# A change to a kernel

A Trainium2 kernel in raw Bass. Each change is traced through the code before it is run; then its result is given, and at the end why.

## The inputs

The reference program's inputs, by name, type and shape:

~~~text
x: float32 [32, 256, 128]
adj: float32 [32, 256, 256]
L0_gnn_w_se: float32 [3, 128]
L0_gnn_b_se: float32 [3]
L0_gnn_conv1_w: float32 [128, 128, 1]
L0_gnn_bn1_g: float32 [128]
L0_gnn_bn1_b: float32 [128]
L0_gnn_bn1_m: float32 [128]
L0_gnn_bn1_v: float32 [128]
L0_gnn_conv2_w: float32 [128, 128, 17]
L0_gnn_bn2_g: float32 [128]
L0_gnn_bn2_b: float32 [128]
L0_gnn_bn2_m: float32 [128]
L0_gnn_bn2_v: float32 [128]
L0_gnn_w_msg: float32 [128, 128]
L0_gnn_b_msg: float32 [128]
L0_gnn_w_ih: float32 [384, 256]
L0_gnn_b_ih: float32 [384]
L0_gnn_w_hh: float32 [384, 128]
L0_gnn_b_hh: float32 [384]
L0_ffn_gate_w: float32 [128, 16]
L0_ffn_gate_b: float32 [16]
L0_ffn_w1: float32 [16, 128, 256]
L0_ffn_w2: float32 [16, 128, 256]
L0_ffn_w3: float32 [16, 256, 128]
L1_gnn_W_t: float32 [128, 128]
L1_gnn_b_t: float32 [128]
L1_gnn_W_h: float32 [128, 128]
L1_gnn_theta: float32 [128, 128]
L1_ffn_gate_w: float32 [128, 8]
L1_ffn_gate_b: float32 [8]
L1_ffn_w1: float32 [8, 128, 512]
L1_ffn_b1: float32 [8, 512]
L1_ffn_w2: float32 [8, 512, 128]
L1_ffn_b2: float32 [8, 128]
L2_gnn_W_rel: float32 [128, 128]
L2_gnn_b_rel: float32 [128]
L2_gnn_W_root: float32 [128, 128]
L2_gnn_ln_gamma: float32 [128]
L2_gnn_ln_beta: float32 [128]
L2_ffn_W_fx: float32 [512, 128]
L2_ffn_b_fx: float32 [512]
L2_ffn_W_x: float32 [512, 128]
L2_ffn_b_x: float32 [512]
L2_ffn_W_slice: float32 [64, 64]
L2_ffn_b_slice: float32 [64]
L2_ffn_temperature: float32 [1, 8, 1, 1]
L2_ffn_hy_in_w: float32 [1168, 512]
L2_ffn_hy_conv_w: float32 [640, 3]
L2_ffn_hy_conv_b: float32 [640]
L2_ffn_hy_dt_bias: float32 [8]
L2_ffn_hy_A_log: float32 [8]
L2_ffn_hy_D: float32 [8]
L2_ffn_hy_fcD_w: float32 [8, 512]
L2_ffn_hy_norm_w: float32 [512]
L2_ffn_hy_out_w: float32 [512, 512]
L2_ffn_out_w: float32 [128, 512]
L2_ffn_out_b: float32 [128]
L3_gnn_Wq: float32 [128, 128]
L3_gnn_Wk: float32 [128, 128]
L3_gnn_Wv: float32 [128, 128]
L3_gnn_Wo: float32 [128, 128]
L3_gnn_bo: float32 [128]
L3_ffn_ln1_w: float32 [128]
L3_ffn_ln2_w: float32 [128]
L3_ffn_wq: float32 [128, 128]
L3_ffn_wk: float32 [64, 128]
L3_ffn_wv: float32 [64, 128]
L3_ffn_wo: float32 [128, 128]
L3_ffn_router_w: float32 [8, 128]
L3_ffn_w1: float32 [8, 341, 128]
L3_ffn_w2: float32 [8, 128, 341]
L3_ffn_w3: float32 [8, 341, 128]
~~~

## The kernel

This version passes the check below. Parts that the changes do not touch are left out, as marked.

~~~python
from contextlib import ExitStack
import numpy as np
import concourse.bass as bass
from concourse import mybir
F32 = mybir.dt.float32
F32R = mybir.dt.float32r
BF16 = mybir.dt.bfloat16
I32 = mybir.dt.int32
U32 = mybir.dt.uint32
ALU = mybir.AluOpType
ACT = mybir.ActivationFunctionType
AX = mybir.AxisListType
ds = bass.ds
P = 128
D = 128
# ... lines 16 to 22 left out
def every_turn(eng, body, count=TURNS, begin=1):
# ... lines 24 to 34 left out
class Layout:
    def __init__(self, **fields):
        self.at, self.cols = {}, 0
        for name, (rows, cols) in fields.items():
            self.at[name] = (self.cols, rows, cols)
            self.cols += cols
    def view(self, region, name):
        c, rows, cols = self.at[name]
        return region[0:rows, c:c + cols]
    def pack(self, arrays):
        out = np.zeros((P, self.cols), np.float32)
        for name, (c, rows, cols) in self.at.items():
            out[0:rows, c:c + cols] = np.reshape(arrays[name], (rows, cols))
        return out
LAYOUT = {}
# ... lines 50 to 55 left out
def begin_phase(nc, c, name, nxt):
    s = {k: c.sem(f"{name}_{k}") for k in ("merged", "var_eps", "rstd")}
    k = c.order.index(name)
    with nc.Block() as block:
        @block.sync
        def _(sp):
            if nxt:
                sp.dma_start(c.block[nxt], c.dram[nxt]).then_inc(c.w_ready[nxt], 16)
            sp.wait_ge(c.w_ready[name], 16)
# ... lines 65 to 72 left out
def rsqrt(v, c, sem):
    y, part = c.rstd, c.between
    then(v, v.tensor_scalar(part[:].bitcast(U32), c.var_eps[:].bitcast(U32), 1, None, ALU.logical_shift_right), sem, 1)
    then(v, v.tensor_scalar(y[:].bitcast(U32), part[:].bitcast(U32), -1.0, float(0x5F3759DF), ALU.mult, ALU.add), sem, 2)
    n = 2
    for _ in range(4):
        then(v, v.scalar_tensor_tensor(part[:], y[:], -0.5, y[:], ALU.mult, ALU.mult), sem, n + 1)
        then(v, v.tensor_tensor(part[:], part[:], c.var_eps[:], ALU.mult), sem, n + 2)
        then(v, v.scalar_tensor_tensor(y[:], part[:], 1.5, y[:], ALU.add, ALU.mult), sem, n + 3)
# ... lines 82 to 85 left out
        ins = v.tensor_scalar(h[:, k, :], c.src[:, t, :], c.rstd[:, ds(t, 1)], c.shift[:, ds(t, 1)],
                              ALU.mult, ALU.add)
# ... lines 88 to 92 left out
        ins = v.bn_stats(c.ST[:, ds(turn * TT + k, 1), :], c.xs[:, k, :])
# ... lines 94 to 107 left out
def wait_past(eng, sem, value):
    if not isinstance(value, int) or value > 0:
        eng.wait_ge(sem, value)
# ... lines 111 to 114 left out
def phase_gnn0(nc, c):
# ... lines 116 to 121 left out
    with ExitStack() as ctx:
        def sb(name, shape):
            return ctx.enter_context(nc.sbuf_tensor("g0_" + name, shape, F32))
        def sem(name):
            return c.sem("g0_" + name)
# ... lines 127 to 144 left out
        B = c.bank
# ... lines 146 to 162 left out
        with nc.Block() as block:
# ... lines 164 to 187 left out
            def _(v):
# ... lines 189 to 220 left out
                def turn(t, par, first, last):
                    second = isinstance(t, int) and t == 1
                    before = None if first else counted(v, t)
# ... lines 224 to 288 left out
            def _(a):
                def evac_hT(t, par):
                    a.wait_ge(hT_ps, t + 1)
                    a.activation(hT[par][:], B[0][:], ACT.Copy).then_inc(hT_ready, 1)
                a.wait_ge(consts, 2)
                evac_hT(0, 0)
                def turn(t, par, first, last):
# ... lines 296 to 309 left out
                    a.activation(sqT, B[4][0:3, :], ACT.Square, bias=w["b_se"]).then_inc(s_ready, 1)
# ... lines 311 to 320 left out
                    a.activation(nmp[:], B[3][:], ACT.Copy).then_inc(nmp_ready, 1)
                    a.wait_ge(xpre_ready, t + 1)
                    a.activation(xconv[:], q[:], ACT.Relu, bias=shift2).then_inc(xconv_ready, 1)
# ... lines 324 to 326 left out
                    a.activation(B[5][:], B[5][:], ACT.Tanh, bias=rz_half[:, 0:1], scale=0.5).then_inc(r_ready, 1)
                    a.wait_ge(z_ps, t + 1)
                    a.activation(B[6][:], B[6][:], ACT.Tanh, bias=rz_half[:, 1:2], scale=0.5).then_inc(z_ready, 1)
                    a.wait_ge(npre_ready, t + 1)
                    a.activation(B[7][:], e[:], ACT.Tanh, bias=w["b_ih"][:, 2:3]).then_inc(n_ready, 1)
# ... lines 332 to 336 left out
            def _(pe):
# ... lines 338 to 349 left out
                def turn(t, par, first, last):
# ... lines 351 to 408 left out
                    for gate, done in ((0, r_ps), (2, n_ps), (1, z_ps)):
                        mm(B[5 + gate][:], w_ih[:, 0, gate, :], xconv[:], start=False, stop=True).then_inc(done, 1)
                every_turn(pe, turn)
                to_tokens(TURNS - 1)
                route.tensor_rank(pe, TURNS - 2)
                route.tensor_hT(pe, TURNS - 1, 1)
                route.tensor_logits(pe, TURNS - 1)
                route.tensor_rank(pe, TURNS - 1)
class Experts:
    def __init__(self, count, hidden, top, gated, eps=0.0, capacity=None):
        self.count, self.hidden, self.top, self.gated = count, hidden, top, gated
        self.eps, self.capacity = eps, capacity
        self.chunks = -(-hidden // P)
        self.tiles = top * TILES + count
# ... lines 423 to 429 stand in the diff
    "ffn3": Experts(8, 341, 2, True, eps=1e-9),
}
FLT_MAX = 3.4028234e38
TOKENS = TILES * P
ROW = D + 4
REGION = 2 * TOKENS
NOWHERE = float(1 << 22)
def moe_fields(m):
# ... lines 438 to 444 stand in the diff
    w = {n: L.view(c.block[name], n) for n in L.at}
    r = c.moe
    moe_table(nc, c, name, m, w, r)
    moe_experts(nc, c, name, m, w, r)
    moe_combine(nc, c, name, m, w, r)
def moe_state(nc, c, name, m, r, ctx):
    def sb(n, shape, dt=F32):
        return ctx.enter_context(nc.sbuf_tensor(f"{name}_{n}", shape, dt))
    r.gate = [sb(f"gate{k}", [P, TILES]) for k in range(m.top)]
    r.used = sb("used", [P, m.count])
    r.ones, r.upto = sb("ones", [P, P]), sb("upto", [P, P])
    r.ones16, r.upto16 = sb("ones16", [P, P], BF16), sb("upto16", [P, P], BF16)
    r.experts, r.offsets = sb("experts", [1, m.tiles // 4], I32), sb("offsets", [1, m.tiles], I32)
    r.pad_at, r.pad = sb("pad_at", [1, m.count], I32), sb("pad", [P, ROW])
    r.tile_order = sb("tile_order", [P, m.tiles])
    r.padded = c.dma_sem[name, "padded", 0]
class Route:
    def __init__(self, nc, c, name, r, ctx, rows_bank, logits_bank, rank_bank, in_phase=True):
# ... lines 463 to 468 left out
        E = m.count
        def sb(n, shape, dt=F32):
            return ctx.enter_context(nc.sbuf_tensor(f"{name}_r_{n}", shape, dt))
        def sem(n):
            return c.sem(f"{name}_r_{n}")
# ... lines 474 to 503 left out
    def vector_begin(self, v):
        v.wait_ge(self.c.w_ready[self.name], 16)
        v.memset(self.r.used[:], 0.0)
        v.memset(self.r.pad[:], 0.0)
        for rows in self.h:
# ... lines 509 to 540 left out
    def vector_first(self, v, t, par, now):
        w = self.w
        v.wait_ge(self.logits_ps, now)
        if "gate_b" in w:
            v.tensor_tensor(self.left[:], self.of_tiles(self.logits_bank), self.experts_(w["gate_b"]), ALU.add).then_inc(self.logits_in, 1)
# ... lines 546 to 554 left out
        first = self.h[par][:, :, D + 1]
# ... lines 556 to 582 left out
    def vector_gates(self, v, t, now):
# ... lines 584 to 588 left out
        if m.top > 1:
# ... lines 590 to 598 left out
            v.tensor_tensor(r.gate[1][:, at], self.second[:], self.pair[:], ALU.mult).then_inc(self.routed, 1)
# ... lines 600 to 602 left out
    def vector_places(self, v, t, par, now):
# ... lines 604 to 611 left out
        if m.capacity:
# ... lines 613 to 618 left out
            v.tensor_tensor(r.gate[0][:, ds(t * TT, TT)], self.den[:], self.kept_f[:], ALU.mult).then_inc(self.routed, 1)
    def pool_begin(self, g):
        r = self.r
        g.memset(r.ones[:], 1.0)
        g.memset(r.upto[:], 1.0).then_inc(self.filled, 1)
        g.wait_ge(self.filled, 1)
        g.affine_select(out=r.upto[:], in_=r.upto[:], compare_op=ALU.is_ge, fill=0.0, base=0,
                        pattern=[[1, P]], channel_multiplier=-1).then_inc(self.filled, 1)
        g.wait_ge(self.filled, 2)
# ... lines 628 to 643 left out
        for par in range(2):
# ... lines 645 to 654 left out
    def scalar_hT(self, a, t):
        a.wait_ge(self.hT_ps, t + 1)
        wait_past(a, self.logits_ps, t)
        if "ln2" in self.w:
            a.activation(self.hT[:], self.rows_bank[:], ACT.Copy, scale=self.w["ln2"]).then_inc(self.hT_ready, 1)
        else:
            a.activation(self.hT[:], self.rows_bank[:], ACT.Copy).then_inc(self.hT_ready, 1)
# ... lines 662 to 681 left out
    def tensor_logits(self, pe, t):
        E = self.m.count
# ... lines 684 to 688 left out
    def tensor_rank(self, pe, t):
        E, r = self.m.count, self.r
# ... lines 691 to 700 left out
def moe_table(nc, c, name, m, w, r):
    E, B = m.count, c.bank
    with ExitStack() as ctx:
        def sb(n, shape, dt=F32):
            return ctx.enter_context(nc.sbuf_tensor(f"{name}_t_{n}", shape, dt))
        def sem(n):
            return c.sem(f"{name}_t_{n}")
        count, room = sb("count", [P, E]), sb("room", [P, E])
        count_i, whole_i = sb("count_i", [P, E], U32), sb("whole_i", [P, E], U32)
        ends = [sb(f"ends{i}", [P, E]) for i in range(2)]
        passed, part = (sb(n, [P, 2, E]) for n in ("passed", "part"))
        expert, number, first, limit, past, local = (sb(n, [P, 2]) for n in "expert number first limit past local".split())
        spread = sb("spread", [P, 4, P])
        packed = sb("packed", [1, m.tiles // 4])
        count_ps, spread_ready, row_ps, step, pads_ready = (sem(n) for n in "count_ps spread_ready row_ps step pads_ready".split())
# ... lines 716 to 719 left out
        with nc.Block() as block:
            @block.tensor
            def _(pe):
                pe.matmul(B[0][:, 0:E], r.ones[:], r.used[:], start=True, stop=True).then_inc(count_ps, 1)
# ... lines 724 to 728 left out
            def _(sp):
                sp.wait_ge(pads_ready, 1)
                for e in range(E):
                    at = sp.value_load(r.pad_at[0:1, e:e + 1], min_val=0, max_val=(E - 1) * REGION + TOKENS)
                    sp.dma_start(c.sorted_rows[ds(at, P), :], r.pad[:]).then_inc(r.padded, 16)
            @block.vector
            def _(v):
# ... lines 736 to 741 left out
                v.tensor_scalar(r.pad_at[:], B[0][0:1, 0:E], 1.0, None, ALU.add).then_inc(pads_ready, 1)
# ... lines 743 to 766 left out
                for k in range(4):
                    col = local if k < 2 else expert
                    ins = v.tensor_scalar(spread[:, k, :], c.ident[:], col[:, k % 2:k % 2 + 1], None, ALU.mult)
                ins.then_inc(spread_ready, 1)
                v.wait_ge(row_ps, 1)
                v.tensor_copy(r.offsets[:], B[1][0:1, 0:m.tiles])
                v.tensor_scalar(r.tile_order[:], B[1][:, 2 * P:2 * P + m.tiles], -1.0, float(E), ALU.mult, ALU.add)
                four = B[1][0:1, 2 * P:2 * P + m.tiles].rearrange("p (q k) -> p q k", k=4)
                done(v.tensor_copy(packed[:], four[:, :, 3]))
                for k in (2, 1, 0):
                    done(v.scalar_tensor_tensor(packed[:], packed[:], float(E), four[:, :, k], ALU.mult, ALU.add))
                v.tensor_copy(r.experts[:], packed[:])
def moe_experts(nc, c, name, m, w, r):
# ... lines 780 to 789 stand in the diff
        def sem(n):
            return c.sem(f"{name}_e_{n}")
        rows_in = [sb(f"rows_in{i}", [P, Q, ROW]) for i in range(2)]
        rows_out = [sb(f"rows_out{i}", [P, Q, D]) for i in range(2)]
# ... lines 794 to 815 stand in the diff
            @block.sync
            def _(sp):
                sp.wait_ge(r.padded, 16 * E)
                def load(q, par, first, last):
                    wait_past(sp, xT_ps, q - 1)
                    wait_past(sp, token_ready, q - 1)
                    for k in range(Q):
                        at = sp.value_load(r.offsets[0:1, ds(q * Q + k, 1)], min_val=0, max_val=(E - 1) * REGION + TOKENS)
                        sp.dma_start(rows_in[par][:, k, :], c.sorted_rows[ds(at, P), :]).then_inc(gathered[par], 16)
                every_turn(sp, load, QUADS)
            @block.gpsimd
# ... lines 827 to 833 stand in the diff
                                             rows_out[par][:, k, :], None).then_inc(scattered[par], 16)
                every_turn(g, scatter, QUADS)
                for par in range(2):
# ... lines 837 to 846 stand in the diff
                    now = counted(v, q + 1)
                    v.tensor_tensor(other[:], rows_in[par][:, :, D + 1], r.tile_order[:, at], ALU.not_equal).then_inc(other_ready, 1)
                    v.wait_ge(other_ready, now)
                    v.scalar_tensor_tensor(other[:], other[:], float(TOKENS), rows_in[par][:, :, D], ALU.mult, ALU.add).then_inc(token_ready, 1)
                    v.wait_ge(token_ready, now)
                    v.tensor_tensor(targets[:, at], other[:], w["spare"][:, at], ALU.min).then_inc(targets_set, 1)
                def results(q, par):
                    experts = [] if m.gated else quad_experts(v, q)
                    wait_past(v, scattered[par], 8 * Q * (q - par))
                    v.wait_ge(targets_set, q + 1)
                    v.tensor_scalar(scatter_at[par][:], targets[:, ds(q * Q, Q)], 0.0, None, ALU.add)
                    v.wait_ge(y_ps, (q + 1) * Q)
                    y = B[6 + par][:].rearrange("p (k d) -> p k d", k=Q)
                    if m.gated:
                        ins = v.tensor_copy(rows_out[par][:], y)
                    else:
                        b2 = w["b2"].rearrange("p (e d) -> p e d", e=E)
                        for k in range(Q):
# ... lines 865 to 886 stand in the diff
            def _(a):
                def evac_xT(q, par):
                    a.wait_ge(xT_ps, q + 1)
                    wait_past(a, h_ps, (q - 1) * Q)
                    if "ln2" in w:
# ... lines 892 to 918 stand in the diff
                    pe.wait_ge(gathered[par], 8 * Q * (q - par) + 16 * Q)
                    wait_past(pe, xT_ready, q)
# ... lines 921 to 955 stand in the diff
                def quad(q, par, first, last):
# ... lines 957 to 975 stand in the diff
        def sb(n, shape, dt=F32):
            return ctx.enter_context(nc.sbuf_tensor(f"{name}_c_{n}", shape, dt))
        def sem(n):
            return c.sem(f"{name}_c_{n}")
        y = [[sb(f"y{i}{k}", [P, TT, D]) for k in range(m.top)] for i in range(2)]
        loaded = [sem(f"loaded{i}") for i in range(2)]
        weighted, summed, used = sem("weighted"), sem("summed"), sem("used")
        if m.capacity:
            finite, instead, lowest = (sb(n, [P, TT, D]) for n in ("finite", "instead", "lowest"))
# ... lines 985 to 1037 left out
def phase_gnn1(nc, c):
# ... lines 1039 to 1041 left out
    B = c.bank
    with ExitStack() as ctx:
        def sb(n, shape, dt=F32):
            return ctx.enter_context(nc.sbuf_tensor(f"g1_{n}", shape, dt))
        def sem(n):
            return c.sem(f"g1_{n}")
# ... lines 1048 to 1050 left out
        one = sb("one", [P, 1])
# ... lines 1052 to 1067 left out
        with nc.Block() as block:
# ... lines 1069 to 1094 left out
            def _(v):
                v.memset(one[:], 1.0).then_inc(one_ready, 1)
# ... lines 1097 to 1115 left out
                def turn(t, par, first, last):
                    second = isinstance(t, int) and t == 1
                    if not first:
                        before = counted(v, t)
# ... lines 1120 to 1157 left out
            def _(a):
                def evac_hT(t, par):
                    a.wait_ge(hT_ps, t + 1)
                    a.activation(hT[par][:], B[0][:], ACT.Copy).then_inc(hT_ready, 1)
                def evac_het(t, par):
                    a.wait_ge(het_ps, t + 1)
                    a.activation(het[par][:], tiles4(B[3][:]), ACT.Copy).then_inc(het_ready, 1)
# ... lines 1165 to 1235 left out
def phase_gnn2(nc, c):
# ... lines 1237 to 1239 left out
    B = c.bank
    def wide(ap):
        return ap[:, None, :].broadcast_to([P, TT, D])
    with ExitStack() as ctx:
        def sb(n, shape, dt=F32):
            return ctx.enter_context(nc.sbuf_tensor(f"g2_{n}", shape, dt))
        def sem(n):
            return c.sem(f"g2_{n}")
        both = [sb(f"both{i}", [P, TT, D]) for i in range(2)]
# ... lines 1249 to 1258 left out
        with nc.Block() as block:
# ... lines 1260 to 1297 left out
            def _(a):
# ... lines 1299 to 1313 left out
                def turn(t, par, first, last):
                    a.wait_ge(hT_ps, t + 1)
                    a.activation(hT[par][:], B[4 * par][:], ACT.Copy).then_inc(hT_ready, 1)
# ... lines 1317 to 1319 left out
                    a.activation(aggT[par][:], B[4 * par + 1][:], ACT.Copy).then_inc(agg_ready, 1)
# ... lines 1321 to 1362 left out
def phase_ffn2(nc, c):
# ... lines 1364 to 1374 left out
    B = c.bank
# ... lines 1376 to 1381 left out
    with ExitStack() as ctx:
        def sb(n, shape, dt=F32):
            return ctx.enter_context(nc.sbuf_tensor(f"f2_{n}", shape, dt))
        def sem(n):
            return c.sem(f"f2_{n}")
# ... lines 1387 to 1425 left out
        with nc.Block() as block:
            @block.gpsimd
            def _(g):
                def turn(t, par, first, last):
                    rows_, now = ds(t * TT, TT), counted(g, t + 1)
                    g.wait_ge(c.w_ready["ffn2"], 16)
# ... lines 1432 to 1448 left out
            def _(v):
# ... lines 1450 to 1454 left out
                v.memset(ones[:], 1.0).then_inc(filled, 1)
# ... lines 1456 to 1458 left out
                v.wait_ge(filled, 1)
                then(v, v.tensor_scalar(ones[:], ones[:], last_row, None, ALU.mult), filled, 2)
                v.tensor_tensor(differ[:], c.ident[:], ones[:], ALU.subtract).then_inc(differ_ready, 1)
# ... lines 1462 to 1526 left out
                def turn(t, par, first, last):
# ... lines 1528 to 1564 left out
                    v.scalar_tensor_tensor(xT[:].rearrange("p k n -> p (k n)"), tx[:], 1.0, xc[:].rearrange("p k a s -> p (k a s)"),
                                           ALU.add, ALU.mult).then_inc(xT_ready, 1)
# ... lines 1567 to 1586 left out
                    v.wait_ge(y_ps, t + 1)
# ... lines 1588 to 1602 left out
            def _(a):
                a.activation(neg_a[:], w["a_log"], ACT.Exp).then_inc(a_exp, 1)
                def evac_hT(t):
                    a.wait_ge(hT_ps, t + 1)
                    a.activation(hT[:], B[0][:], ACT.Copy).then_inc(hT_ready, 1)
                def pooled_piece(t, g):
                    a.wait_ge(ph_ps, t * 2 + g + 1)
                    a.activation(pooled_h[:, g, :], B[4 + 2 * g][:], ACT.Copy).then_inc(ph_ready, 1)
# ... lines 1611 to 1616 left out
                def swT_piece(t, k):
                    a.wait_ge(swT_ps, t * TT + k + 1)
                    a.activation(swT[:, k], B[0][:].rearrange("p (j n) -> p j n", j=KC), ACT.Copy).then_inc(swT_ready, 1)
# ... lines 1620 to 1622 left out
                def tail_y(t):
                    a.wait_ge(yT_ps, t + 1)
                    a.activation(ygT[:].rearrange("p k n -> p (k n)"), B[1][:], ACT.Copy).then_inc(ygT_ready, 1)
# ... lines 1626 to 1632 left out
                def tail_p(t):
                    for g in range(2):
                        a.wait_ge(pm_ps, t * 2 + g + 1)
                        a.activation(pm[:, g].rearrange("p k d -> p (k d)"), B[1 - g][:], ACT.Copy).then_inc(pm_ready, 1)
                def turn(t, par, first, last):
# ... lines 1638 to 1653 left out
                    a.activation(xpad[:, :, :, TAPS2 - 1:], B[5][:].rearrange("p (k a s) -> p k a s", k=KC, a=2), ACT.Copy).then_inc(xpad_ready, 1)
                    a.wait_ge(bcd_ps, t + 1)
                    a.activation(bcpad[:, :, :, TAPS2 - 1:], B[6][0:NS2, 0:2 * P].rearrange("p (k a s) -> p k a s", k=2, a=2), ACT.Copy)
                    a.activation(dtr[:], B[6][:, 2 * P:2 * P + 2 * HEADS2], ACT.Copy).then_inc(bcd_ready, 1)
# ... lines 1658 to 1670 left out
                    a.activation(xtok[:], B[5][:], ACT.Copy).then_inc(xtok_ready, 1)
# ... lines 1672 to 1684 left out
            def _(pe):
# ... lines 1686 to 1756 left out
                def turn(t, par, first, last):
# ... lines 1758 to 1828 left out
                    ins.then_inc(y_ps, 1)
# ... lines 1830 to 1839 left out
def phase_gnn3(nc, c):
# ... lines 1841 to 1843 left out
    B = c.bank
    NH, VW, QUADS = 8, 32, 4
    MISC, T_BANK, PV, S = (B[0][:], (B[1][:], B[6][:]), B[7][:], [B[i][:] for i in range(2, 6)])
    with ExitStack() as ctx:
        def sb(n, shape, dt=F32):
            return ctx.enter_context(nc.sbuf_tensor(f"{name}_{n}", shape, dt))
        def sem(n):
            return c.sem(f"{name}_{n}")
# ... lines 1852 to 1871 left out
        with nc.Block() as block:
            @block.sync
            def _(sp):
                def load(t, par, first, last):
                    if not first:
                        wait_past(sp, pt_ready, (t - 1) * 4 * QUADS)
# ... lines 1878 to 1880 left out
            def _(g):
                def turn(t, par, first, last):
                    rows_, now = ds(t * TT, TT), counted(g, t + 1)
                    g.wait_ge(c.w_ready[name], 16)
# ... lines 1885 to 1889 left out
            def _(v):
                for one in vv:
                    v.memset(one[:, :, :, HD_G:], 0.0).then_inc(fill, 1)
                v.wait_ge(fill, 2)
                for one in vv:
                    v.memset(one[:, :, :, HD_G:HD_G + 1], 1.0).then_inc(fill, 1)
# ... lines 1896 to 1915 left out
                def norm_o(t, parity):
                    v.wait_ge(oT_ps, 2 * t + parity + 1)
                    part = MISC.rearrange("p (k i d) -> p k i d", k=TT, d=32)
                    v.reciprocal(rsum[:, parity, :, :], part[:, :, :, HD_G]).then_inc(rsum_ready, 1)
# ... lines 1920 to 1951 left out
            def _(a):
# ... lines 1953 to 1957 left out
                def evac_k(t, par):
                    a.wait_ge(k_ps, t + 1)
                    a.activation(kT[par][:], MISC, ACT.Copy).then_inc(k_ready, 1)
                def evac_v(t, par):
                    a.wait_ge(v_ps, t + 1)
                    a.activation(vv[par][:, :, :, 0:HD_G], MISC.rearrange("p (k i d) -> p k i d", k=TT, i=NH),
                                 ACT.Copy).then_inc(v_ready, 1)
                def exp(t, q):
                    n = t * QUADS + q
                    wait_past(a, pt_ps, 4 * (n - 1))
                    for j in range(4):
                        a.wait_ge(low_ready, 4 * n + j + 1)
                        for qt in range(2):
                            ins = a.activation(prob[q % 2][:, j, qt, :], S[j][:, qt * NODES:qt * NODES + NODES], ACT.Exp,
                                               bias=low[q % 2][:, j, qt:qt + 1], scale=-1.0)
                        ins.then_inc(exp_ready, 1)
                def evac_o(t, par, q):
# ... lines 1975 to 1979 left out
                    a.activation(oe[parity][:, g * NODES:(g + 1) * NODES], PV[:, 0:NODES], ACT.Copy).then_inc(oe_ready, 1)
                def evac_onT(t):
                    a.wait_ge(onT_ps, t + 1)
                    a.activation(onT[:], MISC, ACT.Copy).then_inc(onT_ready, 1)
# ... lines 1984 to 2020 left out
            def _(pe):
# ... lines 2022 to 2077 left out
                def outputs_T(t, parity, end=0):
                    pe.wait_ge(oe_ready, t * QUADS + 3 + parity)
# ... lines 2080 to 2140 left out
def phase_att3(nc, c):
# ... lines 2142 to 2144 left out
    NH, QUADS = 4, 2
# ... lines 2146 to 2151 left out
    with ExitStack() as ctx:
        def sb(n, shape, dt=F32):
            return ctx.enter_context(nc.sbuf_tensor(f"{name}_{n}", shape, dt))
        def sem(n):
            return c.sem(f"{name}_{n}")
# ... lines 2157 to 2181 left out
        with nc.Block() as block:
# ... lines 2183 to 2199 left out
            def _(v):
                var = c.MV[:, :, 1]
                v.wait_ge(c.w_ready[name], 16)
                v.tensor_copy(far16[:], w["far"])
                v.tensor_copy(ident16[:], c.ident[:]).then_inc(once, 1)
# ... lines 2205 to 2258 left out
                def turn(t, par, first, last):
                    two, three = counted(v, t - 1), counted(v, t - 2)
                    def T(q, j):
# ... lines 2262 to 2312 left out
            def _(a):
# ... lines 2314 to 2324 left out
                def evac_hT(t):
                    a.wait_ge(hT_ps, t + 1)
                    wait_past(a, v_ps, t)
                    a.activation(hT[:], M0, ACT.Copy, scale=w["ln1"]).then_inc(hT_ready, 1)
                def evac_v(t, par):
                    a.wait_ge(v_ps, t + 1)
                    a.activation(vv[par][:], M0.rearrange("p (k i d) -> p k i d", k=TT, i=NH), ACT.Copy).then_inc(v_ready, 1)
                def exp(t, par, q, j):
# ... lines 2333 to 2335 left out
                    for qt, (c0, keys) in enumerate(SPAN):
                        ins = a.activation(prob[q][:, j, c0:c0 + keys], S[j][:, c0:c0 + keys], ACT.Exp,
                                           bias=low[q][:, j, qt:qt + 1], scale=-1.0,
                                           accum_out=sums[par][:, 2 * q + qt, j:j + 1])
                    ins.then_inc(exp_ready, 1)
                def evac_T(t, par, q, j):
# ... lines 2342 to 2344 left out
                    a.activation(probT[q][:, j, :], T_BANK[:, 0:WIDTH], ACT.Copy).then_inc(pt_ready, 1)
                def evac_o(t, q):
                    a.wait_ge(pv_ps, t * QUADS + q + 1)
                    if q == 0:
                        wait_past(a, oT_ps, t)
                    a.activation(oe[:, q * NODES:(q + 1) * NODES], PV[:, 0:NODES], ACT.Copy).then_inc(oe_ready, 1)
                def evac_onT(t):
                    a.wait_ge(onT_ps, t + 1)
                    a.activation(onT[:], M0, ACT.Copy).then_inc(onT_ready, 1)
# ... lines 2354 to 2359 left out
                def turn(t, par, first, last):
                    def T(q, j):
# ... lines 2362 to 2405 left out
            def _(pe):
# ... lines 2407 to 2467 left out
                def outputs_T(t, end=False):
                    pe.wait_ge(oe_ready, (t + 1) * QUADS)
# ... lines 2470 to 2497 left out
                def turn(t, par, first, last):
                    def T(q, j):
# ... lines 2500 to 2554 left out
def program(nc, dram, order):
    with ExitStack() as ctx:
# ... lines 2557 to 2559 left out
        def sb(name, shape, dt=F32):
            return ctx.enter_context(nc.sbuf_tensor(name, shape, dt))
        c.sem = lambda name: ctx.enter_context(nc.semaphore(name))
# ... lines 2563 to 2567 left out
        c.ident = sb("ident", [P, P])
# ... lines 2569 to 2577 left out
        c.bank = [ctx.enter_context(nc.psum_tensor(f"bank{i}", [P, 512], F32)) for i in range(8)]
        c.dma_sem = {(name, n, i): c.sem(f"{name}_{n}{i}") for name in MOE for n in ("dispatched", "gathered", "scattered", "padded") for i in range(1 if n == "padded" else 2)}
        c.w_ready = {n: c.sem("w_ready_" + n) for n in order}
# ... lines 2581 to 2588 left out
        with nc.Block() as block:
            @block.sync
            def _(sp):
                sp.dma_start(c.block[order[0]], dram[order[0]]).then_inc(c.w_ready[order[0]], 16)
# ... lines 2593 to 2595 left out
            def _(g):
                g.memset(c.minus_half[:], -0.5)
                g.memset(c.tick[:], 0.0)
                g.memset(c.ident[:], 0.0).then_inc(zeroed, 1)
# ... lines 2600 to 2610 left out
        for k, name in enumerate(order):
# ... lines 2612 to 2618 left out
            with ExitStack() as phase:
                used = []
                def sem(n):
                    used.append(phase.enter_context(nc.semaphore(n)))
                    return used[-1]
# ... lines 2624 to 2626 left out
                with nc.Block() as block:
                    @block.gpsimd
                    def _(g):
                        for one in used:
                            g.sem_clear(one)
# ... lines 2632 to 2637 left out
def rows(a):
    return np.broadcast_to(np.reshape(a, (1, -1)), (P, np.size(a)))
def moe_numbers(m):
    lane = np.arange(P)[:, None]
    return dict(order=rows(m.count - np.arange(m.count)), base=rows(np.arange(m.count) * REGION - 1),
                tile_row=P * (lane + P * np.arange(2)), token=lane + P * np.arange(TILES),
                spare=2 * TOKENS + lane + P * np.arange(m.tiles))
def layout_arrays(inp):
# ... lines 2646 to 2648 left out
        return {k[len(prefix):]: v for k, v in g.items() if k.startswith(prefix)}
    a = of("L0_gnn_")
    out["gnn0"] = dict(
        conv1=a["conv1_w"][:, :, 0].T, conv2=a["conv2_w"].transpose(1, 2, 0), w_se=a["w_se"].T, b_se=a["b_se"],
        bn=np.stack([a[f"bn{l}_{k}"] for l in (1, 2) for k in "gbmv"], 1), w_msg=a["w_msg"].T, b_msg=rows(a["b_msg"]),
        w_ih=a["w_ih"].reshape(3, D, 2, D).transpose(3, 2, 0, 1), w_hh=a["w_hh"].reshape(3, D, D).transpose(2, 0, 1),
        b_ih=a["b_ih"].reshape(3, D).T, b_hh=a["b_hh"].reshape(3, D).T)
    for name, prefix in (("ffn0", "L0_ffn_"), ("ffn1", "L1_ffn_")):
        a, m = of(prefix), MOE[name]
        first = np.concatenate([a["w1"], a["w2"]], 2) if m.gated else a["w1"]
# ... lines 2659 to 2665 stand in the diff
    out["gnn2"] = dict(w_rel=a["W_rel"], w_root=a["W_root"], b_rel=rows(a["b_rel"]), gamma=rows(a["ln_gamma"]), beta=rows(a["ln_beta"]))
    a = of("L2_ffn_")
    diagonal = np.zeros((P, P), np.float32)
    for k in range(2):
        diagonal[k * SL:(k + 1) * SL, k * SL:(k + 1) * SL] = a["W_slice"].T
    def chunks(m):
        return m.reshape(KC, P, -1).transpose(1, 0, 2)
    i = np.arange(P)
    same = i[:, None] // SL == i[None, :] // SL
    conv, cb = a["hy_conv_w"], a["hy_conv_b"]
    out["ffn2"] = dict(
        w_fx=a["W_fx"].T, b_fx=rows(a["b_fx"]), w_x=chunks(a["W_x"]), b_x=a["b_x"].reshape(KC, P).T, w_slice=diagonal,
# ... lines 2678 to 2690 left out
    d = np.arange(P) % HD_A
    turned = np.arange(P) // HD_A * HD_A + (d + HD_A // 2) % HD_A
    kv = np.arange(P) // HD_A // 2 * HD_A + d
    angle = np.outer(1.0 / 10000.0 ** (np.arange(0, HD_A, 2, dtype=np.float32) / HD_A),
                     np.arange(NODES, dtype=np.float32))[d % (HD_A // 2)]
    q, k_ = np.arange(P)[:, None], np.arange(NODES)[None, :]
    far = (k_[:, :P] > q) * np.float32(1e30)
    out["att3"] = dict(
        ln1=a["ln1_w"], wq=a["wq"].T, wq_rot=a["wq"].T[:, turned], wk=a["wk"].T[:, kv], wk_rot=a["wk"].T[:, kv[turned]],
        wv=a["wv"].T[:, kv], cos=np.cos(angle), sin=np.sin(angle) * np.where(d < HD_A // 2, -1, 1)[:, None],
        far=far, wo=a["wo"].T)
# ... lines 2702 to 2709 stand in the diff
def kernel(**inputs):
    import concourse.bacc as _bacc
    from concourse.bass_utils import run_bass_kernel_spmd as _run
    adj = np.asarray(inputs["adj"])
    arrays = {"x": np.ascontiguousarray(np.asarray(inputs["x"]).reshape(-1, D)),
              "adj": np.ascontiguousarray(adj.reshape(-1, NODES)),
              "adjT": np.ascontiguousarray(adj.transpose(0, 2, 1).reshape(-1, NODES))}
    arrays.update(layout_arrays(inputs))
    nc = _bacc.Bacc("TRN2", target_bir_lowering=False, num_devices=1)
    dram = {n: nc.dram_tensor("in_" + n, a.shape, F32, kind="ExternalInput").ap() for n, a in arrays.items()}
# ... lines 2720 to 2723 left out
~~~

## The check

Each version is built for the chip and then run in the instruction-level simulator with its race detector on. The run must end, and the outputs must be finite and agree with the reference within bounds. A version can fail by a data race, a semaphore race, a deadlock, NaN or inf, wrong values, a read of memory that it has not written, or a refusal by the build. The simulator fills memory that was never written with NaN and refuses most reads of bytes that still belong to an earlier tile.

## Change 1, to the kernel above

~~~diff
--- before.py
+++ after.py
@@ -423,7 +423,8 @@
         assert self.tiles % 8 == 0
         self.bits = count.bit_length() - 1
         assert 1 << self.bits == count
-        self.width = 2 * hidden if gated else hidden
+        self.padded = self.chunks * P
+        self.width = 2 * self.padded if gated else self.padded
 MOE = {
     "ffn0": Experts(16, 256, 2, True),
     "ffn1": Experts(8, 512, 1, False, capacity=int(np.ceil(1.25 * TILES * P / 8))),
@@ -438,7 +439,7 @@
     return {"gate_w": (P, m.count), "w1": (P, m.count * m.width), "w3": (P, m.count * m.chunks * D),
             "order": (P, m.count), "base": (P, m.count), "tile_row": (P, 2), "token": (P, TILES), "spare": (P, m.tiles)}
 LAYOUT["ffn0"] = Layout(gate_b=(P, 16), **moe_fields(MOE["ffn0"]))
-LAYOUT["ffn1"] = Layout(gate_b=(P, 8), b1=(P, 8 * 512), b2=(P, 8 * D), **moe_fields(MOE["ffn1"]))
+LAYOUT["ffn1"] = Layout(gate_b=(P, 8), b1=(P, 8 * 4), b2=(P, 8 * D), **moe_fields(MOE["ffn1"]))
 LAYOUT["ffn3"] = Layout(ln2=(P, 1), **moe_fields(MOE["ffn3"]))
 def phase_moe(nc, c, name):
     m, L = MOE[name], LAYOUT[name]
@@ -780,10 +781,12 @@
     E, NCH, B = m.count, m.chunks, c.bank
     Q = 4
     QUADS = m.tiles // Q
+    HALF = m.padded
     split = m.width > 512
     w1 = w["w1"].rearrange("p (e h) -> p e h", e=E)
     w3 = w["w3"].rearrange("p (e c d) -> p e c d", e=E, c=NCH)
-    LAG_T, LAG_Y = 1, 2
+    LAG = AHEAD = 2
+    PART = m.width // 2
     with ExitStack() as ctx:
         def sb(n, shape, dt=F32):
             return ctx.enter_context(nc.sbuf_tensor(f"{name}_e_{n}", shape, dt))
@@ -794,22 +797,26 @@
         scatter_at = [sb(f"scatter_at{i}", [P, Q], U32) for i in range(2)]
         targets, other = sb("targets", [P, m.tiles]), sb("other", [P, Q])
         xT = [sb(f"xT{i}", [P, Q * P]) for i in range(2)]
-        act = [sb(f"act{i}", [P, m.hidden]) for i in range(2)] if m.gated else None
-        hid = [sb(f"hid{i}", [P, NCH * P]) for i in range(Q)]
-        hidT = [sb(f"hidT{i}", [P, NCH * P]) for i in range(2)]
-        (filled, other_ready, token_ready, targets_set, xT_ps, xT_ready, h_ps, act_ready, hid_ready, hidT_ps, hidT_ready, y_ps,
-         y_ready) = (sem(n) for n in (
-             "filled other_ready token_ready targets_set xT_ps xT_ready h_ps act_ready hid_ready hidT_ps hidT_ready y_ps "
-             "y_ready").split())
+        act = [sb(f"act{i}", [P, HALF]) for i in range(2)] if m.gated else None
+        hid = [sb(f"hid{i}", [P, HALF]) for i in range(Q)]
+        mine = [sb(f"mine{i}", [P, m.width]) for i in range(Q)]
+        (mine_act, mine_vec, other_ready, token_ready, targets_set, xT_ps, xT_ready, h_ps, act_ready, hid_ready, y_ps, y_ready) = (sem(n) for n in (
+            "mine_act mine_vec other_ready token_ready targets_set xT_ps xT_ready h_ps act_ready hid_ready y_ps y_ready").split())
         gathered, scattered = ([c.dma_sem[name, n, i] for i in range(2)] for n in ("gathered", "scattered"))
         def first_banks(k):
             if split:
                 i = 1 + 2 * (k % 2)
-                return B[i][:, 0:m.hidden], B[i + 1][:, 0:m.hidden]
-            return B[1 + k][:, 0:m.hidden], B[1 + k][:, m.hidden:m.width]
+                return B[i][:, 0:HALF], B[i + 1][:, 0:HALF]
+            return B[1 + k][:, 0:HALF], B[1 + k][:, HALF:m.width]
+        def chunk(ap, ch):
+            return ap[:, ch * P:(ch + 1) * P]
+        def bias(e, ch):
+            return w["b1"].rearrange("p (e c) -> p e c", e=E)[:, ds(e, 1), ch]
         def quad_experts(eng, q):
             four = eng.value_load(r.experts[0:1, ds(q, 1)], min_val=0, max_val=E ** Q - 1)
             return [(four >> (m.bits * k)) & (E - 1) for k in range(Q)]
+        def ahead(k, now, after):
+            return mine[(k + AHEAD) % Q], now[k + AHEAD] if k + AHEAD < Q else after[k + AHEAD - Q]
         def unit_before(q, par, k, lag):
             return (q, par, k - lag) if k >= lag else (q - 1, 1 - par, k - lag + Q)
         with nc.Block() as block:
@@ -827,7 +834,7 @@
             def _(g):
                 def scatter(q, par, first, last):
                     done = counted(g, q + 1)
-                    g.wait_ge(filled, 1)
+                    g.wait_ge(c.w_ready[name], 16)
                     g.wait_ge(y_ready, done)
                     for k in range(Q):
                         g.indirect_dma_start(c.y_rows, bass.IndirectOffsetOnAxis(scatter_at[par][:, k:k + 1], 0),
@@ -837,10 +844,6 @@
                     g.wait_ge(scattered[par], 16 * Q * (QUADS // 2))
             @block.vector
             def _(v):
-                for one in hid:
-                    ins = v.memset(one[:], 0.0)
-                ins.then_inc(filled, 1)
-                v.wait_ge(filled, 1)
                 def set_targets(q, par):
                     v.wait_ge(gathered[par], 8 * Q * (q - par) + 16 * Q)
                     at = ds(q * Q, Q)
@@ -865,22 +868,30 @@
                             ins = v.tensor_tensor(rows_out[par][:, k:k + 1, :], y[:, k:k + 1, :], b2[:, ds(experts[k], 1), :], ALU.add)
                     ins.then_inc(y_ready, 1)
                 def quad(q, par, first, last):
-                    experts = [] if m.gated else quad_experts(v, q)
+                    experts = quad_experts(v, q)
+                    after = None if last else quad_experts(v, q + 1)
                     for k in range(Q):
                         u = q * Q + k
                         gate, up = first_banks(k)
-                        wait_past(v, hidT_ps, u - Q + 1)
+                        if not (last and k + AHEAD >= Q):
+                            wait_past(v, h_ps, u + AHEAD - Q + 1)
+                            place, e = ahead(k, experts, after)
+                            v.tensor_scalar(place[:, None, PART:], w1[:, ds(e, 1), PART:], 1.0, None, ALU.mult).then_inc(mine_vec, 1)
+                        wait_past(v, y_ps, u - Q + 1)
                         if m.gated:
                             v.wait_ge(act_ready, u + 1)
-                            v.tensor_tensor(hid[k][:, 0:m.hidden], act[k % 2][:], up, ALU.mult).then_inc(hid_ready, 1)
-                        else:
-                            b1 = w["b1"].rearrange("p (e h) -> p e h", e=E)[:, ds(experts[k], 1), :]
+                            v.tensor_tensor(hid[k][:], act[k % 2][:], up, ALU.mult).then_inc(hid_ready, 1)
+                        elif k % 2:
                             v.wait_ge(h_ps, u + 1)
-                            v.tensor_tensor(hid[k][:, None, :], gate[:, None, :], b1, ALU.add).then_inc(hid_ready, 1)
+                            for ch in range(NCH):
+                                ins = v.tensor_scalar(chunk(hid[k][:], ch), chunk(gate, ch), bias(experts[k], ch), 0.0, ALU.add, ALU.max)
+                            ins.then_inc(hid_ready, 1)
                         if k == 0:
                             set_targets(q, par)
                         if k == 3 and not first:
                             results(q - 1, 1 - par)
+                for k, e in zip(range(AHEAD), quad_experts(v, 0)):
+                    v.tensor_scalar(mine[k][:, None, PART:], w1[:, ds(e, 1), PART:], 1.0, None, ALU.mult).then_inc(mine_vec, 1)
                 every_turn(v, quad, QUADS)
                 results(QUADS - 1, 1)
             @block.scalar
@@ -892,27 +903,32 @@
                         a.activation(xT[par][:], B[0][:], ACT.Copy, scale=w["ln2"]).then_inc(xT_ready, 1)
                     else:
                         a.activation(xT[par][:], B[0][:], ACT.Copy).then_inc(xT_ready, 1)
+                for k, e in zip(range(AHEAD), quad_experts(a, 0)):
+                    a.activation(mine[k][:, None, 0:PART], w1[:, ds(e, 1), 0:PART], ACT.Copy).then_inc(mine_act, 1)
                 evac_xT(0, 0)
-                def evac_hidT(q, par, k):
-                    u = q * Q + k
-                    a.wait_ge(hidT_ps, u + 1)
-                    wait_past(a, y_ps, u - 1)
-                    a.activation(hidT[k % 2][:], B[5][:, 0:NCH * P], ACT.Copy if m.gated else ACT.Relu).then_inc(hidT_ready, 1)
                 def quad(q, par, first, last):
+                    experts = quad_experts(a, q)
+                    after = None if last else quad_experts(a, q + 1)
                     for k in range(Q):
                         u = q * Q + k
                         gate, up = first_banks(k)
+                        if not (last and k + AHEAD >= Q):
+                            wait_past(a, h_ps, u + AHEAD - Q + 1)
+                            place, e = ahead(k, experts, after)
+                            a.activation(place[:, None, 0:PART], w1[:, ds(e, 1), 0:PART], ACT.Copy).then_inc(mine_act, 1)
                         if m.gated:
                             a.wait_ge(h_ps, u + 1)
                             wait_past(a, hid_ready, u - 1)
                             a.activation(act[k % 2][:], gate, ACT.Silu).then_inc(act_ready, 1)
-                        if not (first and k < LAG_T):
-                            evac_hidT(*unit_before(q, par, k, LAG_T))
+                        elif k % 2 == 0:
+                            a.wait_ge(h_ps, u + 1)
+                            wait_past(a, y_ps, u - Q + 1)
+                            for ch in range(NCH):
+                                ins = a.activation(chunk(hid[k][:], ch), chunk(gate, ch), ACT.Relu, bias=bias(experts[k], ch))
+                            ins.then_inc(act_ready, 1)
                         if k == 1 and not last:
                             evac_xT(q + 1, 1 - par)
                 every_turn(a, quad, QUADS)
-                for k in range(LAG_T):
-                    evac_hidT(*unit_before(QUADS, 0, k, LAG_T))
             @block.tensor
             def _(pe):
                 def to_features(q, par):
@@ -921,35 +937,35 @@
                     for k in range(Q):
                         ins = pe.transpose(B[0][:, k * P:(k + 1) * P], rows_in[par][:, k, 0:D], c.ident[:])
                     ins.then_inc(xT_ps, 1)
-                def first_product(q, par, k, e):
+                def wait_hidden(q, k):
+                    if m.gated:
+                        wait_past(pe, hid_ready, q * Q + k + 1)
+                    else:
+                        wait_past(pe, hid_ready if k % 2 else act_ready, q * 2 + k // 2 + 1)
+                def first_product(q, par, k):
                     u = q * Q + k
                     if k == 0:
                         pe.wait_ge(xT_ready, q + 1)
-                    wait_past(pe, hid_ready, u - (2 if split else Q) + 1)
-                    gate, up = first_banks(k)
+                    if split:
+                        wait_past(pe, hid_ready, u - 1)
+                    else:
+                        wait_hidden(q - 1, k)
                     x = xT[par][:, k * P:(k + 1) * P]
-                    weights = w1[:, ds(e, 1), :].rearrange("p e h -> p (e h)")
-                    if split:
-                        pe.matmul(gate, x, weights[:, 0:m.hidden], start=True, stop=True)
-                        ins = pe.matmul(up, x, weights[:, m.hidden:m.width], start=True, stop=True)
-                    else:
-                        ins = pe.matmul(B[1 + k][:, 0:m.width], x, weights, start=True, stop=True)
+                    weights = mine[k][:]
+                    pe.wait_ge(mine_act, u + 1)
+                    pe.wait_ge(mine_vec, u + 1)
+                    for i, part in enumerate(first_banks(k) if m.gated else first_banks(k)[0:1]):
+                        for ch in range(NCH):
+                            ins = pe.matmul(chunk(part, ch), chunk(weights[:, i * HALF:(i + 1) * HALF], ch), x, start=True, stop=True)
                     ins.then_inc(h_ps, 1)
-                def transpose_hidden(q, par, k):
-                    u = q * Q + k
-                    pe.wait_ge(hid_ready, u + 1)
-                    wait_past(pe, hidT_ready, u)
-                    for ch in range(NCH):
-                        ins = pe.transpose(B[5][:, ch * P:(ch + 1) * P], hid[k][:, ch * P:(ch + 1) * P], c.ident[:])
-                    ins.then_inc(hidT_ps, 1)
                 def second_product(q, par, k, e):
                     u = q * Q + k
-                    pe.wait_ge(hidT_ready, u + 1)
+                    wait_hidden(q, k)
                     if k == 0:
                         wait_past(pe, y_ready, q - 1)
                     for ch in range(NCH):
                         weights = w3[:, ds(e, 1), ch, :].rearrange("p e d -> p (e d)")
-                        ins = pe.matmul(B[6 + par][:, k * D:(k + 1) * D], hidT[k % 2][:, ch * P:(ch + 1) * P], weights,
+                        ins = pe.matmul(B[6 + par][:, k * D:(k + 1) * D], chunk(hid[k][:], ch), weights,
                                         start=(ch == 0), stop=(ch == NCH - 1))
                     ins.then_inc(y_ps, 1)
                 to_features(0, 0)
@@ -957,19 +973,15 @@
                     now = quad_experts(pe, q)
                     before = now if first else quad_experts(pe, q - 1)
                     for k in range(Q):
-                        first_product(q, par, k, now[k])
+                        first_product(q, par, k)
                         if k == 0 and not last:
                             to_features(q + 1, 1 - par)
-                        if not (first and k < LAG_T):
-                            transpose_hidden(*unit_before(q, par, k, LAG_T))
-                        if not (first and k < LAG_Y):
-                            second_product(*unit_before(q, par, k, LAG_Y), now[k - LAG_Y] if k >= LAG_Y else before[k - LAG_Y])
+                        if not (first and k < LAG):
+                            second_product(*unit_before(q, par, k, LAG), now[k - LAG] if k >= LAG else before[k - LAG])
                 every_turn(pe, quad, QUADS)
                 before = quad_experts(pe, QUADS - 1)
-                for k in range(LAG_Y):
-                    if k < LAG_T:
-                        transpose_hidden(*unit_before(QUADS, 0, k, LAG_T))
-                    second_product(*unit_before(QUADS, 0, k, LAG_Y), before[k - LAG_Y])
+                for k in range(LAG):
+                    second_product(*unit_before(QUADS, 0, k, LAG), before[k - LAG])
 def moe_combine(nc, c, name, m, w, r):
     ends = name == c.order[-1]
     with ExitStack() as ctx:
@@ -2659,7 +2671,7 @@
         second = a["w3"] if m.gated else a["w2"]
         out[name] = dict(gate_w=a["gate_w"], gate_b=rows(a["gate_b"]), w1=first.transpose(1, 0, 2),
                          w3=second.reshape(m.count, m.chunks, P, D).transpose(2, 0, 1, 3), **moe_numbers(m))
-    out["ffn1"].update(b1=rows(a["b1"]), b2=rows(a["b2"]))
+    out["ffn1"].update(b1=a["b1"].reshape(m.count, m.chunks, P).transpose(2, 0, 1), b2=rows(a["b2"]))
     a = of("L1_gnn_")
     out["gnn1"] = dict(theta=a["theta"], w_t=a["W_t"], w_h=a["W_h"], b_t=rows(a["b_t"]))
     a = of("L2_gnn_")
@@ -2702,8 +2714,10 @@
     m = MOE["ffn3"]
     second = np.zeros((m.count, 3 * P, D), np.float32)
     second[:, 0:m.hidden] = a["w2"].transpose(0, 2, 1)
-    first = np.concatenate([a["w1"], a["w3"]], 1)
-    out["ffn3"] = dict(ln2=a["ln2_w"], gate_w=a["router_w"].T, w1=first.transpose(2, 0, 1),
+    first = np.zeros((D, m.count, 2, m.padded), np.float32)
+    for k, part in enumerate((a["w1"], a["w3"])):
+        first[:, :, k, 0:m.hidden] = part.transpose(2, 0, 1)
+    out["ffn3"] = dict(ln2=a["ln2_w"], gate_w=a["router_w"].T, w1=first,
                        w3=second.reshape(m.count, m.chunks, P, D).transpose(2, 0, 1, 3), **moe_numbers(m))
     return {n: LAYOUT[n].pack(out[n]) for n in out}
 ORDER = ["gnn0", "ffn0", "gnn1", "ffn1", "gnn2", "ffn2", "gnn3", "att3", "ffn3"]
~~~

### Trace

1. Hunks in order.
   - Experts: new `padded = chunks * P`; `width` derives from it.
   - LAYOUT ffn1: `b1` shrinks to 8*4 columns.
   - moe_experts head: `HALF`, `LAG = AHEAD = 2`, `PART`.
   - Buffers and semaphores: `hidT` and `filled` go; `mine[4]`, `mine_act`, `mine_vec` come; `first_banks` uses HALF; helpers `chunk`, `bias`, `ahead` appear.
   - Pool: waits on `w_ready` instead of `filled`.
   - Vector: memsets of `hid` go; half of each expert's w1 is copied to `mine`; `hid` is written directly, odd units only when not gated.
   - Scalar: copies the other half; `evac_hidT` goes; even units of ffn1 get Relu with bias.
   - Tensor: first product gives hidden by token; the transpose goes; bank 5 falls unused.
   - Host: `b1` transposed; ffn3's w1 padded.

2. Sizes. ffn0: hidden 256, chunks 2, padded 256, width 512, not split. ffn1: 512, 4, 512, 512, not split. ffn3: 341, 3, 384, 768, split. PART is 256, 256, 384. Not split gated uses columns 0:256 and 256:512 of `B[1+k]`; split uses two banks, 384 columns each. All stay within one 512-column bank. For ffn1 the second slice is 512:512, empty, and the old `m.hidden:m.width` gave the same numbers; only element `[0:1]` is used by PE.

3. Does the first product compute the right thing? `pe.matmul(chunk(part, ch), chunk(weights...), x, ...)`: stationary [D,128 hidden], moving [D,128 tokens], output hidden by tokens. The second takes `chunk(hid[k][:], ch)` as stationary [128 hidden,128 tokens] and w3 [128 hidden,D], giving tokens by D. This is what B[6+par] held before. Contraction chunks match `w3`'s `(e c d)` order.

4. Several `start=True` matmuls go into one bank. By the Trainium skill's PSUM page a first matmul clears bits over the bank and not data. Each chunk is one complete product, so nothing accumulates across the clears. The second product opens its groups one after another in B[6+par], each finished before the next begins.

5. Host layout. ffn3: `first` is (D,8,2,384); `part.transpose(2, 0, 1)` is (D,8,341), which fits `[:, :, k, 0:341]`. Flattened per expert it is gate 0:384, up 384:768, as `(e h)` and `i * HALF` read it. Hidden rows 341..383: gate 0, up 0, silu(0)*0 = 0, and `second` is zero there too. The removed memset of `hid` therefore loses nothing, since all 384 columns are now written. ffn0: concatenated 256+256 equals width. ffn1 `b1`: reshape(8,4,128).transpose(2,0,1) is (128,8,4), 32 columns; `bias` reads `[:, ds(e, 1), ch]`, a [P,1]. After the loop `m` is MOE["ffn1"], so the reshape uses 8 and 4.

6. Filling `mine`. Preload: units 0 and 1, each `mine_act` and `mine_vec` +1. Unit u fills slot (k+2)%4 for unit u+2, so after unit u both counters are u+3. PE waits for u+1 on both: unit 0 needs 1, unit 1 needs 2, unit 2 needs 3, which arrives in unit 0's body. Last quad: k=0,1 fill slots 2,3 from `now`; k=2,3 skip. Total 4*QUADS, exactly what the last wait asks. ACT covers 0:PART and DVE PART:width, so the whole row is written.

7. Is `mine` overwritten while PE reads it? The slot for u+2 was last read by unit u-2. The wait is h_ps >= u-1, meaning units 0..u-2 finished; h_ps sits on the last matmul and matmuls complete in order. At u=2 the value is 1 and slot 0 is free. At u=0,1 the values are -1 and 0, skipped, and slots 2,3 are fresh. Middle trip u=9: h_ps >= 8, units 0..7, slot 3 last read by 7.

8. Expert selection: `ahead` parses as the pair (buffer, conditional). k=0 gives now[2]; k=3 gives after[1], unit q+1 k=1. Right. In the last quad `after` is None but never indexed.

9. Hidden counters. Gated: hid_ready is u+1 after unit u. ffn1: odd units add hid_ready, giving 2q+1 at k=1 and 2q+2 at k=3; even units add act_ready likewise. `q * 2 + k // 2 + 1` matches both. With q-1 at q=0 it is -1 or 0, skipped. At q=1, k=2: act_ready >= 2, unit 2 evacuated, so B[3] may be rewritten. Split: hid_ready >= u-1 covers unit u-2 on the same bank pair; hid waited for act_ready, so the gate read is finished as well.

10. `hid[k]` reuse: both writers wait y_ps >= u-3, the second product of u-4. For gated the only writer is DVE, which waits too. ffn1 even units: ACT has its own `wait_past(a, y_ps, u - Q + 1)`. `act[k % 2]`: hid_ready >= u-1 covers u-2's read. Bias adds and Relu before the second product equal the old sequence.

11. Removed waits: `hidT_ps`, `hidT_ready` guarded only hidT, B[5] and the old hid. PSUM banks shared by two engines at once? In ffn0 DVE reads `up` of a bank after act_ready for that unit, so ACT's read has finished. In ffn1 a bank has one reader. y banks: v reads B[6+(1-par)] at k=3 after y_ps >= 4q, while PE is in B[6+par]; PE returns at q+1 after y_ready >= q, which `results(q-1)` supplies.

12. Deadlock? PE unit u needs copies issued in unit u-2, whose waits are h_ps >= u-3. In the split case it also needs hid of u-2, which needs act of u-2, h_ps >= u-1, y_ps >= u-5; PE issues second(u-6) in unit u-4. v at 4q+3 needs y_ps 4q, issued at PE unit 4q+1. PE unit 4q+2's second product of k=0 needs y_ready q-1, given at v unit 4q-1. Tail: PE drains units 4*QUADS-2 and -1 with before[-2], before[-1], the right experts, and then `results(QUADS-1, 1)` passes. No cycle.

13. Who writes `r.experts`, `w1` before the new earliest reads by DVE and ACT? `v.tensor_copy(r.experts[:], packed[:])` ends moe_table's block without an increment; the sync engine's `value_load` of `r.offsets` in the new block rests on the same block boundary, though Block's exit code is not printed. w1 arrives under w_ready, waited in begin_phase by `sp.wait_ge(c.w_ready[name], 16)` and in `vector_begin`, several blocks earlier. Pool's new wait on w_ready is met already at 16.

14. Legality. `tensor_scalar` with a [P,1] pointer at a register offset already occurs as `c.rstd[:, ds(t, 1)]`; an immediate 0.0 beside it is allowed. ACT bias at a register offset is new among the printed lines; a [P,1] pointer is a legal bias, and the Trainium skill does not say a register start is refused. The stationary operand is now static `mine`. DVE has one PSUM input in each op.

15. `quad_experts(v, q + 1)` in a loop turn: `last` is peeled, so q+1 is at most QUADS-1 at run time. How every_turn bounds q for the builder is left out. Register pressure rises on DVE and ACT; the allocator is not shown.

16. Space, ffn3: mine 12288, less hidT 3072, act and hid growth 344+688, w1 2752: about 13000 bytes more. ffn1's block falls by 16256. The total cannot be formed from the printed lines.

17. Weighing: no counter, slot, layout or bank fails. The riskiest new access is the overwrite of `mine[(k + AHEAD) % Q]`, closed by `wait_past(…, h_ps, u + AHEAD - Q + 1)`. What remains is a build refusal over space, registers or the bound of q+1, none shown by a line. The forecast is a pass.

Verdict before the run: it passes the check (chance of passing: 79 in 100).

### Result

The version passed the check. It also gave the right result on a Trainium2 chip.

## Why change 1 passed

A near version failed with a data race:

~~~text
PsumBankConflict: PSUM bank conflict (core 0): DVE READ(bank1) and the earlier Activation READ(bank1) both use PSUM bank 1, partitions 0-31, and nothing orders them: the earlier instruction is Activation instruction #873 and engine DVE is only synchronized with Activation instructions through #871.
Prior Instruction I-10031 : ACT Activation out=[dt.float32@ffn1_e_hid0_set:[[512, 128], [1, 128]]] in=[dt.float32@bank1_set:[[512, 128], [1, 128]], dt.float32@constants_set:R[Activation_tmp_10029][[16292, 128], [4, 1]], 1, 0] func=ActivationFunctionType.Relu 
[cut]
~~~

From that version to this one:

~~~diff
--- before.py
+++ after.py
@@ -788,5 +788,4 @@
     LAG = AHEAD = 2
     PART = m.width // 2
-    ON_ACT = NCH // 2
     with ExitStack() as ctx:
         def sb(n, shape, dt=F32):
@@ -883,7 +882,7 @@
                             v.wait_ge(act_ready, u + 1)
                             v.tensor_tensor(hid[k][:], act[k % 2][:], up, ALU.mult).then_inc(hid_ready, 1)
-                        else:
+                        elif k % 2:
                             v.wait_ge(h_ps, u + 1)
-                            for ch in range(ON_ACT, NCH):
+                            for ch in range(NCH):
                                 ins = v.tensor_scalar(chunk(hid[k][:], ch), chunk(gate, ch), bias(experts[k], ch), 0.0, ALU.add, ALU.max)
                             ins.then_inc(hid_ready, 1)
@@ -918,11 +917,12 @@
                             place, e = ahead(k, experts, after)
                             a.activation(place[:, None, 0:PART], w1[:, ds(e, 1), 0:PART], ACT.Copy).then_inc(mine_act, 1)
-                        a.wait_ge(h_ps, u + 1)
                         if m.gated:
+                            a.wait_ge(h_ps, u + 1)
                             wait_past(a, hid_ready, u - 1)
                             a.activation(act[k % 2][:], gate, ACT.Silu).then_inc(act_ready, 1)
-                        else:
+                        elif k % 2 == 0:
+                            a.wait_ge(h_ps, u + 1)
                             wait_past(a, y_ps, u - Q + 1)
-                            for ch in range(ON_ACT):
+                            for ch in range(NCH):
                                 ins = a.activation(chunk(hid[k][:], ch), chunk(gate, ch), ACT.Relu, bias=bias(experts[k], ch))
                             ins.then_inc(act_ready, 1)
@@ -938,11 +938,17 @@
                         ins = pe.transpose(B[0][:, k * P:(k + 1) * P], rows_in[par][:, k, 0:D], c.ident[:])
                     ins.then_inc(xT_ps, 1)
+                def wait_hidden(q, k):
+                    if m.gated:
+                        wait_past(pe, hid_ready, q * Q + k + 1)
+                    else:
+                        wait_past(pe, hid_ready if k % 2 else act_ready, q * 2 + k // 2 + 1)
                 def first_product(q, par, k):
                     u = q * Q + k
                     if k == 0:
                         pe.wait_ge(xT_ready, q + 1)
-                    wait_past(pe, hid_ready, u - (2 if split else Q) + 1)
-                    if not m.gated:
-                        wait_past(pe, act_ready, u - Q + 1)
+                    if split:
+                        wait_past(pe, hid_ready, u - 1)
+                    else:
+                        wait_hidden(q - 1, k)
                     x = xT[par][:, k * P:(k + 1) * P]
                     weights = mine[k][:]
@@ -955,7 +961,5 @@
                 def second_product(q, par, k, e):
                     u = q * Q + k
-                    pe.wait_ge(hid_ready, u + 1)
-                    if not m.gated:
-                        pe.wait_ge(act_ready, u + 1)
+                    wait_hidden(q, k)
                     if k == 0:
                         wait_past(pe, y_ready, q - 1)
~~~

The easiest place to break is ffn1's evacuation of the first product. `first_banks` puts unit k in `B[1 + k]`, and all four 128-column chunks share that bank. Here one engine takes a whole unit: ACT under `elif k % 2 == 0:` (banks 1 and 3), DVE under `elif k % 2:` (banks 2 and 4). Each loops over `range(NCH)`.

The near version split each unit's chunks. ACT took `range(ON_ACT)` and DVE took `range(ON_ACT, NCH)`, both behind only `h_ps` and the older `y_ps`, so nothing ordered the two engines. The message shows it: ACT's Relu into `ffn1_e_hid0_set` reads bank 1, and DVE also reads bank 1 while synchronised only through #871, not #873. The DVE instruction is not named; it is likely the `tensor_scalar` over `chunk(gate, ch)`.

Disjoint columns do not help. The PSUM skill page states that two engines on one bank and 32-partition quadrant collide, reads against reads included.

`wait_hidden` follows the split: PE waits on `hid_ready` for odd k and `act_ready` for even k, with target `q * 2 + k // 2 + 1`. In the gated phases both engines read the hidden banks, and `v.wait_ge(act_ready, u + 1)` orders them where `gate` and `up` share a bank.

The trace in hindsight. The forecast was right. Step 11 decided it with "In ffn1 a bank has one reader", and for ffn0 with `act_ready`; step 9 checked the matching counters.

Step 16 is false: "act and hid growth 344+688". Old `hid` was `NCH * P` = 384 columns and new `HALF` is 384, so `hid` grows by 0. Only `act` grows, 2 × 43 × 4 = 344 bytes. The sum is 12288 - 3072 + 344 + 2752 = 12312 bytes, not "about 13000".

Steps 13, 15 and 16 left open the Block exit, the bound of `q + 1`, register pressure and total space; step 14 left the register-offset bias. The build and the simulator pass settle these for this version, and the chip run gave the right result. Steps 13 and 15 rested on left-out lines.

To carry over. When PSUM evacuation is shared between ScalarE and VectorE, check by bank and quadrant, not by column, that each bank has one reader per unit or a semaphore between the two. Then recount the consumer's waits for the semaphore that each unit now increments.
